# Pruning and re-basing semaphore waits in the attention pair pipeline and in the feed-forward and expert chunk pipeline

A Trainium2 kernel in raw Bass, reviewed for correctness before it was run.

## The reference

~~~python
import numpy as np
import jax
import jax.numpy as jnp
def _softmax(x, axis=-1):
    return jax.nn.softmax(x, axis=axis)
def _gelu(x):
    return jax.nn.gelu(x, approximate=True)
def _silu(x):
    return jax.nn.silu(x)
def _sigmoid(x):
    return jax.nn.sigmoid(x)
def _layernorm(x, axis=-1, eps=1e-05):
    m = jnp.mean(x, axis=axis, keepdims=True)
    v = jnp.var(x, axis=axis, keepdims=True)
    return (x - m) / jnp.sqrt(v + eps)
def _scatter_add(tgt, idx, src, axis=0):
    return tgt.at[idx].add(src)
def _segment_sum(src, seg, n):
    return jax.ops.segment_sum(src, seg, n)
kernel_name = 'mk_seq_preln_d2_jaxref_r8_4a1d2a'
def setup_inputs(seed: int=0):
    np.random.seed(seed)
    _w = jnp.asarray
    def _L0_attn_setup():
        import math
        import jax, jax.numpy as jnp
        import numpy as np
        NUM_HEADS = 16
        NUM_BUCKETS = 32
        def _relative_position_bucket(relative_position):
            num_buckets = NUM_BUCKETS
            n = jnp.maximum(-relative_position, 0)
            max_exact = num_buckets // 2
            is_small = n < max_exact
            n_safe = jnp.maximum(n, 1).astype(jnp.float32)
            val_if_large = max_exact + (jnp.log(n_safe / max_exact) / math.log(num_buckets / max_exact) * (num_buckets - max_exact)).astype(jnp.int32)
            val_if_large = jnp.minimum(val_if_large, num_buckets - 1)
            return jnp.where(is_small, n, val_if_large)
        key = jax.random.key(seed)
        ks = jax.random.split(key, 8)
        B, S, D = (2, 256, 128)
        s = 1.0 / math.sqrt(D)
        return {'hidden_states': jax.random.normal(ks[0], (B, S, D), jnp.float32), 'Wq': jax.random.normal(ks[1], (D, D), jnp.float32) * s, 'bq': jnp.zeros((D,), jnp.float32), 'Wk': jax.random.normal(ks[2], (D, D), jnp.float32) * s, 'bk': jnp.zeros((D,), jnp.float32), 'Wv': jax.random.normal(ks[3], (D, D), jnp.float32) * s, 'bv': jnp.zeros((D,), jnp.float32), 'rel_bias': jax.random.normal(ks[4], (NUM_BUCKETS, NUM_HEADS), jnp.float32) * 0.02}
    _L0_attn_in = _L0_attn_setup()
    def _L0_ffn_setup():
        import jax, jax.numpy as jnp
        import numpy as np
        DIM = 128
        def _reference_tuple_inner(x, W_r, W_k, W_v, mu_r, mu_k):
            B, T, C = x.shape
            x_prev = jnp.concatenate([jnp.zeros((B, 1, C), x.dtype), x[:, :-1, :]], axis=1)
            xr = mu_r * x + (1.0 - mu_r) * x_prev
            xk = mu_k * x + (1.0 - mu_k) * x_prev
            r = jax.nn.sigmoid(jnp.einsum('btc,dc->btd', xr, W_r))
            k = jnp.einsum('btc,dc->btd', xk, W_k)
            k_act = jnp.square(jax.nn.relu(k))
            out = r * jnp.einsum('btc,dc->btd', k_act, W_v)
            new_state = x[:, -1, :]
            return (out, new_state)
        key = jax.random.key(seed)
        ks = jax.random.split(key, 6)
        B, T, C = (8, 256, DIM)
        x = jax.random.normal(ks[0], (B, T, C), dtype=jnp.float32)
        s = 1.0 / np.sqrt(C)
        W_r = jax.random.uniform(ks[1], (C, C), jnp.float32, -s, s)
        W_k = jax.random.uniform(ks[2], (C, C), jnp.float32, -s, s)
        W_v = jax.random.uniform(ks[3], (C, C), jnp.float32, -s, s)
        mu_r = jax.random.uniform(ks[4], (C,), jnp.float32)
        mu_k = jax.random.uniform(ks[5], (C,), jnp.float32)
        return {'x': x, 'W_r': W_r, 'W_k': W_k, 'W_v': W_v, 'mu_r': mu_r, 'mu_k': mu_k}
    _L0_ffn_in = _L0_ffn_setup()
    def _L1_attn_setup():
        import jax, jax.numpy as jnp
        import numpy as np
        L, B, D, FF = (512, 4, 128, 512)
        EPS = 1e-05
        def layer_norm(x, w, b):
            mu = jnp.mean(x, axis=-1, keepdims=True)
            var = jnp.var(x, axis=-1, keepdims=True)
            return (x - mu) * jax.lax.rsqrt(var + EPS) * w + b
        def spiral_conv(h, lmlg, theta, last_conv_init):
            seq_len = h.shape[0]
            gamma = jnp.exp(-jnp.exp(lmlg))
            c = gamma * jnp.exp(1j * theta.astype(jnp.complex64))
            n = jnp.arange(seq_len)[:, None]
            filt = jnp.power(c[None, :], n)
            filt_fft = jnp.fft.fft(filt, n=2 * seq_len, axis=0)
            x_fft = jnp.fft.fft(h.astype(jnp.complex64), n=2 * seq_len, axis=0)
            conv = jnp.fft.ifft(filt_fft[:, None, :] * x_fft, axis=0)[:seq_len]
            last_conv = jax.lax.stop_gradient(jnp.broadcast_to(last_conv_init[None, :], (h.shape[1], h.shape[2]))).astype(jnp.complex64)
            conv_with_past = conv + last_conv[None, :, :] * filt[:, None, :] * c[None, None, :]
            return conv_with_past.real * h
        key = jax.random.key(seed)
        ks = jax.random.split(key, 10)
        return {'x': jax.random.normal(ks[0], (L, B, D), dtype=jnp.float32), 'lmlg': jax.random.normal(ks[1], (D,), dtype=jnp.float32), 'theta': jax.random.normal(ks[2], (D,), dtype=jnp.float32), 'last_conv_init': jax.random.normal(ks[3], (D,), dtype=jnp.float32), 'ln_w': jax.random.normal(ks[4], (D,), dtype=jnp.float32) * 0.1 + 1.0, 'ln_b': jax.random.normal(ks[5], (D,), dtype=jnp.float32) * 0.1, 'w1': jax.random.normal(ks[6], (D, FF), dtype=jnp.float32) / np.sqrt(D), 'b1': jax.random.normal(ks[7], (FF,), dtype=jnp.float32) * 0.02, 'w2': jax.random.normal(ks[8], (FF, D), dtype=jnp.float32) / np.sqrt(FF), 'b2': jax.random.normal(ks[9], (D,), dtype=jnp.float32) * 0.02}
    _L1_attn_in = _L1_attn_setup()
    def _L1_ffn_setup():
        import jax, jax.numpy as jnp
        import numpy as np
        DIM = 128
        HIDDEN = 352
        NUM_EXPERTS = 8
        TOP_K = 2
        BATCH, SEQ = (4, 256)
        key = jax.random.key(seed)
        ks = jax.random.split(key, 5)
        x = jax.random.normal(ks[0], (BATCH, SEQ, DIM), dtype=jnp.float32)
        gate_w = jax.random.normal(ks[1], (NUM_EXPERTS, DIM), dtype=jnp.float32) * 0.02
        w1 = jax.random.normal(ks[2], (NUM_EXPERTS, HIDDEN, DIM), dtype=jnp.float32) * 0.02
        w3 = jax.random.normal(ks[3], (NUM_EXPERTS, HIDDEN, DIM), dtype=jnp.float32) * 0.02
        w2 = jax.random.normal(ks[4], (NUM_EXPERTS, DIM, HIDDEN), dtype=jnp.float32) * 0.02
        return {'x': x, 'gate_w': gate_w, 'w1': w1, 'w3': w3, 'w2': w2}
    _L1_ffn_in = _L1_ffn_setup()
    _d = {'L0_attn_hidden_states': _L0_attn_in['hidden_states'], 'L0_attn_Wq': _L0_attn_in['Wq'], 'L0_attn_bq': _L0_attn_in['bq'], 'L0_attn_Wk': _L0_attn_in['Wk'], 'L0_attn_bk': _L0_attn_in['bk'], 'L0_attn_Wv': _L0_attn_in['Wv'], 'L0_attn_bv': _L0_attn_in['bv'], 'L0_attn_rel_bias': _L0_attn_in['rel_bias'], 'L0_ffn_W_r': _L0_ffn_in['W_r'], 'L0_ffn_W_k': _L0_ffn_in['W_k'], 'L0_ffn_W_v': _L0_ffn_in['W_v'], 'L0_ffn_mu_r': _L0_ffn_in['mu_r'], 'L0_ffn_mu_k': _L0_ffn_in['mu_k'], 'L1_attn_lmlg': _L1_attn_in['lmlg'], 'L1_attn_theta': _L1_attn_in['theta'], 'L1_attn_last_conv_init': _L1_attn_in['last_conv_init'], 'L1_attn_ln_w': _L1_attn_in['ln_w'], 'L1_attn_ln_b': _L1_attn_in['ln_b'], 'L1_attn_w1': _L1_attn_in['w1'], 'L1_attn_b1': _L1_attn_in['b1'], 'L1_attn_w2': _L1_attn_in['w2'], 'L1_attn_b2': _L1_attn_in['b2'], 'L1_ffn_gate_w': _L1_ffn_in['gate_w'], 'L1_ffn_w1': _L1_ffn_in['w1'], 'L1_ffn_w3': _L1_ffn_in['w3'], 'L1_ffn_w2': _L1_ffn_in['w2']}
    _x0 = _d['L0_attn_hidden_states']
    _d['L0_attn_hidden_states'] = jax.random.normal(jax.random.fold_in(jax.random.key(seed), 1), (2, 1024, 128), dtype=_x0.dtype)
    del _x0
    return _d
def reference(L0_attn_hidden_states, L0_attn_Wq, L0_attn_bq, L0_attn_Wk, L0_attn_bk, L0_attn_Wv, L0_attn_bv, L0_attn_rel_bias, L0_ffn_W_r, L0_ffn_W_k, L0_ffn_W_v, L0_ffn_mu_r, L0_ffn_mu_k, L1_attn_lmlg, L1_attn_theta, L1_attn_last_conv_init, L1_attn_ln_w, L1_attn_ln_b, L1_attn_w1, L1_attn_b1, L1_attn_w2, L1_attn_b2, L1_ffn_gate_w, L1_ffn_w1, L1_ffn_w3, L1_ffn_w2):
    def _L0_attn_ref(hidden_states, Wq, bq, Wk, bk, Wv, bv, rel_bias):
        import math
        import jax, jax.numpy as jnp
        import numpy as np
        NUM_HEADS = 16
        NUM_BUCKETS = 32
        def _relative_position_bucket(relative_position):
            num_buckets = NUM_BUCKETS
            n = jnp.maximum(-relative_position, 0)
            max_exact = num_buckets // 2
            is_small = n < max_exact
            n_safe = jnp.maximum(n, 1).astype(jnp.float32)
            val_if_large = max_exact + (jnp.log(n_safe / max_exact) / math.log(num_buckets / max_exact) * (num_buckets - max_exact)).astype(jnp.int32)
            val_if_large = jnp.minimum(val_if_large, num_buckets - 1)
            return jnp.where(is_small, n, val_if_large)
        B, S, D = hidden_states.shape
        H = NUM_HEADS
        dh = D // H
        q = (hidden_states @ Wq + bq).reshape(B, S, H, dh)
        k = (hidden_states @ Wk + bk).reshape(B, S, H, dh)
        v = (hidden_states @ Wv + bv).reshape(B, S, H, dh)
        scores = jnp.einsum('bqhd,bkhd->bhqk', q, k) / math.sqrt(dh)
        ctx_pos = jnp.arange(S)[:, None]
        mem_pos = jnp.arange(S)[None, :]
        buckets = _relative_position_bucket(mem_pos - ctx_pos)
        bias = rel_bias[buckets]
        bias = jnp.transpose(bias, (2, 0, 1))
        scores = scores + bias[None]
        attn = jax.nn.softmax(scores, axis=-1)
        context = jnp.einsum('bhqk,bkhd->bqhd', attn, v).reshape(B, S, D)
        return context
    def _L0_ffn_ref(x, W_r, W_k, W_v, mu_r, mu_k):
        import jax, jax.numpy as jnp
        import numpy as np
        DIM = 128
        def _reference_tuple_inner(x, W_r, W_k, W_v, mu_r, mu_k):
            B, T, C = x.shape
            x_prev = jnp.concatenate([jnp.zeros((B, 1, C), x.dtype), x[:, :-1, :]], axis=1)
            xr = mu_r * x + (1.0 - mu_r) * x_prev
            xk = mu_k * x + (1.0 - mu_k) * x_prev
            r = jax.nn.sigmoid(jnp.einsum('btc,dc->btd', xr, W_r))
            k = jnp.einsum('btc,dc->btd', xk, W_k)
            k_act = jnp.square(jax.nn.relu(k))
            out = r * jnp.einsum('btc,dc->btd', k_act, W_v)
            new_state = x[:, -1, :]
            return (out, new_state)
        return _reference_tuple_inner(x, W_r, W_k, W_v, mu_r, mu_k)[0]
    def _L1_attn_ref(x, lmlg, theta, last_conv_init, ln_w, ln_b, w1, b1, w2, b2):
        import jax, jax.numpy as jnp
        import numpy as np
        L, B, D, FF = (512, 4, 128, 512)
        EPS = 1e-05
        def layer_norm(x, w, b):
            mu = jnp.mean(x, axis=-1, keepdims=True)
            var = jnp.var(x, axis=-1, keepdims=True)
            return (x - mu) * jax.lax.rsqrt(var + EPS) * w + b
        def spiral_conv(h, lmlg, theta, last_conv_init):
            seq_len = h.shape[0]
            gamma = jnp.exp(-jnp.exp(lmlg))
            c = gamma * jnp.exp(1j * theta.astype(jnp.complex64))
            n = jnp.arange(seq_len)[:, None]
            filt = jnp.power(c[None, :], n)
            filt_fft = jnp.fft.fft(filt, n=2 * seq_len, axis=0)
            x_fft = jnp.fft.fft(h.astype(jnp.complex64), n=2 * seq_len, axis=0)
            conv = jnp.fft.ifft(filt_fft[:, None, :] * x_fft, axis=0)[:seq_len]
            last_conv = jax.lax.stop_gradient(jnp.broadcast_to(last_conv_init[None, :], (h.shape[1], h.shape[2]))).astype(jnp.complex64)
            conv_with_past = conv + last_conv[None, :, :] * filt[:, None, :] * c[None, None, :]
            return conv_with_past.real * h
        h = layer_norm(x, ln_w, ln_b)
        x = spiral_conv(h, lmlg, theta, last_conv_init) + x
        h = layer_norm(x, ln_w, ln_b)
        h = jax.nn.silu(h @ w1 + b1) @ w2 + b2
        return x + h
    def _L1_ffn_ref(x, gate_w, w1, w3, w2):
        import jax, jax.numpy as jnp
        import numpy as np
        DIM = 128
        HIDDEN = 352
        NUM_EXPERTS = 8
        TOP_K = 2
        BATCH, SEQ = (4, 256)
        orig_shape = x.shape
        xf = x.reshape(-1, x.shape[-1])
        T = xf.shape[0]
        E, K = (gate_w.shape[0], TOP_K)
        scores = jax.nn.softmax(xf @ gate_w.T, axis=-1)
        expert_weights, expert_indices = jax.lax.top_k(scores, K)
        expert_weights = expert_weights / jnp.sum(expert_weights, axis=-1, keepdims=True)
        x_rep = jnp.repeat(xf, K, axis=0)
        flat_idx = expert_indices.reshape(-1)
        y = jnp.zeros_like(x_rep)
        for e in range(E):
            m = (flat_idx == e)[:, None]
            xe = jnp.where(m, x_rep, 0.0)
            h = jax.nn.silu(xe @ w1[e].T) * (xe @ w3[e].T)
            out = h @ w2[e].T
            y = y + jnp.where(m, out, 0.0)
        y = jnp.sum(y.reshape(T, K, -1) * expert_weights[..., None], axis=1)
        return y.reshape(orig_shape)
    x = L0_attn_hidden_states
    x = x + _L0_attn_ref(_layernorm(x, axis=-1), L0_attn_Wq, L0_attn_bq, L0_attn_Wk, L0_attn_bk, L0_attn_Wv, L0_attn_bv, L0_attn_rel_bias)
    x = x + _L0_ffn_ref(_layernorm(x, axis=-1), L0_ffn_W_r, L0_ffn_W_k, L0_ffn_W_v, L0_ffn_mu_r, L0_ffn_mu_k)
    x = x + _L1_attn_ref(_layernorm(x, axis=-1), L1_attn_lmlg, L1_attn_theta, L1_attn_last_conv_init, L1_attn_ln_w, L1_attn_ln_b, L1_attn_w1, L1_attn_b1, L1_attn_w2, L1_attn_b2)
    x = x + _L1_ffn_ref(_layernorm(x, axis=-1), L1_ffn_gate_w, L1_ffn_w1, L1_ffn_w3, L1_ffn_w2)
    return x
_drawn_inputs = setup_inputs
def setup_inputs(seed=0):
    import zlib
    import numpy as np
    out = dict(_drawn_inputs(seed))
    spreads = {'L0_attn_bq': (0.0, 0.774), 'L0_attn_bk': (0.0, 0.8), 'L0_attn_bv': (0.0, 0.1)}
    factors = {'L0_attn_rel_bias': 8.0,
     'L0_ffn_W_r': 2.864,
     'L0_ffn_mu_r': 5.726,
     'L1_attn_b1': 8.0,
     'L1_attn_b2': 6.997,
     'L1_ffn_gate_w': 8.0,
     'L1_ffn_w1': 8.0,
     'L1_ffn_w3': 8.0,
     'L1_ffn_w2': 8.0}
    for name, (base, spread) in spreads.items():
        noise = np.random.default_rng([zlib.crc32(name.encode()), seed]).standard_normal(out[name].shape)
        drawn = base * np.exp(spread * noise) if base else spread * noise
        out[name] = jnp.asarray(drawn.astype(out[name].dtype))
    for name, factor in factors.items():
        out[name] = (out[name] * factor).astype(out[name].dtype)
    return out
~~~

## The kernel before

This version passed the check below.

Parts that the change does not touch are left out, as marked.

~~~python
import concourse.bass as bass
from concourse import mybir
from concourse.alu_op_type import AluOpType as ALU
from contextlib import ExitStack
import numpy as np
F32 = mybir.dt.float32
F32R = mybir.dt.float32r
U32 = mybir.dt.uint32
ACT = mybir.ActivationFunctionType
AX = mybir.AxisListType
B, S, D = 2, 1024, 128
H = 16
DH = D // H
NB = 32
NBLK = S // 128
PAIRS = B * H // 2
BAND = 32
EPS = 1e-5
DIAG, EDGE, STEP = 0, 256, 416
WCOLS = 544
ROW_STEP = 32
ROW_MAX = 46
# ... lines 23 to 34 left out
def step_rows():
    rows = np.zeros((16, S), np.float32)
    for r in range(1, NBLK):
        rows[2 * (r - 1):2 * r, :128 * r] = 1
    rows[14:16] = 1
# ... lines 40 to 58 left out
def attention_block(nc, ctx, io, X, CTXH, ID, later_loads, loaded):
    (x, Wq, bq, Wk, bk, Wv, bv, rel, ident_d, flip_d, sel_d, rows_d) = io
    def dram(name, shape):
        return nc.dram_tensor(name, shape, F32, kind="Internal").ap()
    QD, KD = dram("q_parts", (2, B * D, S)), dram("k_parts", (2, B * D, S))
    LD = dram("step_values", (2 * H, 16, S))
    WD = dram("bias_vectors", (2 * H, 3, WCOLS))
    MD = dram("row_maxima", (PAIRS, 2, 2, S))
    def sb(name, shape, dt=F32):
        return ctx.enter_context(nc.sbuf_tensor("sb_" + name, shape, dt))
    def pb(name, shape):
        return ctx.enter_context(nc.psum_tensor(name, shape, F32))
    def sem(name):
        return ctx.enter_context(nc.semaphore(name))
    XT = sb("xn_T", [128, B * S])
    XN = sb("xn", [128, 2, 4, D])
    WQ, WK, WV = sb("wq", [D, D]), sb("wk", [D, D]), sb("wv", [D, D])
    BQ, BK, BV = sb("bq_col", [D, 1]), sb("bk_col", [D, 1]), sb("bv_rows", [128, D])
    REL, SEL = sb("rel", [NB, 2 * H]), sb("sel", [NB, WCOLS])
    FLIP, FLIPR = sb("flip", [128, 128]), sb("flip_r", [128, 128], F32R)
    ROWS = sb("rows", [48, S])
    W3 = sb("bias_w", [2 * H, 3, WCOLS])
    ZERO = sb("zeros", [128, 1024])
    VH = sb("v_by_pair", [128, PAIRS, NBLK, 16])
    QF, KF = sb("q_full", [128, 512]), sb("k_full", [128, 512])
    QP, KP = sb("q_hi_lo", [128, 2, 2, 512]), sb("k_hi_lo", [128, 2, 2, 512])
    ST, MV = sb("ln_stats", [128, 4, 6]), sb("ln_mv", [128, 4, 2])
    VE, RSTD, MHALF = sb("ln_ve", [128, 4]), sb("ln_rstd", [128, 4]), sb("minus_half", [128, 4])
    QO, KO = sb("q_operand", [128, 3, 2, S], F32R), sb("k_operand", [128, 3, 2, S], F32R)
    TT = sb("bias_tables", [128, 3, 2, 3, 160], F32R)
    VB = sb("v_operand", [128, 3, 2, NBLK, 32])
    P = sb("probs", [128, 2, 2, S])
    SC = sb("band_scores", [128, 2, 160])
    MX = sb("max_parts", [128, 3, 2, NBLK, 3])
    M, MHL, MR = sb("row_max", [128, 2, NBLK]), sb("max_hi_lo", [128, 2, 2, NBLK]), sb("max_rows", [32, 128])
    CT, RC = sb("context_T", [128, 512]), sb("inv_sum", [128, 4, 4])
    PA = [pb(f"psA{n}", [128, S]) for n in range(2)]
    PB = [pb(f"psB{n}", [128, 512]) for n in range(2)]
    PV, PM = pb("psV", [128, 512]), pb("psM", [128, 512])
    names = ("w_in zero_ready half_ready x_ve x_rstd xn_ready xt_psum xt_ready q_psum k_psum v_psum qk_read v_read "
             "qk_split w_psum w_ready w_out step_out rows_ready flip_ready vb_zero vb_ready a_ready a_used "
             "b_ready exp_done pv_done evac_done max_parts max_psum max_rows max_out max_in ctx_psum ctx_used "
             "zeroed m_step r_step own_v").split()
    s = {n: sem(n) for n in names}
# ... lines 103 to 105 left out
    LOADS = 11
    AHEAD = 5
# ... lines 108 to 122 left out
    def _(sp):
# ... lines 124 to 137 left out
        sp.wait_ge(s["step_out"], 64)
        for r in range(1, NBLK):
            sp.dma_start(LD[:, 2 * (r - 1):2 * r, 128 * r:128 * r + 128],
                         W3[:, 1:3, STEP:STEP + 128]).then_inc(s["step_out"], 16)
# ... lines 142 to 168 left out
                         ).then_inc(s["max_in"], 16)
        for out in qk_out:
            sp.wait_ge(out, 16 * 8)
        sp.wait_ge(s["w_out"], 16)
        sp.wait_ge(s["step_out"], 16 * (4 + 7))
        sp.wait_ge(s["rows_ready"], 3)
        load(Pair(0, 0))
        load(Pair(0, 1))
        maxima(Pair(0, 0))
        def do_pair(p, first=False, left=2):
            if left == 2:
                if not first:
                    sp.wait_ge(s["b_ready"], p.n * 32)
                load(p + 2)
            if left:
                maxima(p + 1)
        steady(sp, do_pair)
    @block.gpsimd
    def _(pool):
        pool.memset(MHALF[:], -0.5).then_inc(s["half_ready"], 1)
        pool.memset(ZERO[:], 0.0).then_inc(s["zero_ready"], 1)
        pool.wait_ge(s["half_ready"], 1)
        for c in range(4):
            pool.wait_ge(s["x_ve"], c + 1)
            pool.tensor_tensor(RSTD[:], VE[:], MHALF[:], ALU.pow).then_inc(s["x_rstd"], 1)
            if c == 0:
                pool.memset(QO[:].bitcast(U32), 0).then_inc(s["zeroed"], 1)
                pool.memset(KO[:].bitcast(U32), 0).then_inc(s["zeroed"], 1)
        pool.memset(VB[:], 0.0).then_inc(s["vb_zero"], 1)
        pool.wait_ge(s["vb_zero"], 1)
        pool.memset(VB[:, :, :, :, DH:DH + 1], 1.0).then_inc(s["vb_zero"], 1)
        pool.wait_ge(s["v_read"], 4)
        pool.wait_ge(s["vb_zero"], 2)
        def values(p):
            for a in range(2):
                pool.tensor_copy(VB[:, p.set, a, :, 0:DH],
                                 VH[:, bass.ds(p.n, 1), :, a * DH:a * DH + DH].rearrange("p o n c -> p (o n) c")
                                 ).then_inc(s["vb_ready"], 1)
        values(Pair(0, 0))
        def do_pair(p, first=False, left=2):
            if left:
                if not first:
                    pool.wait_ge(s["pv_done"], (p.n - 1) * NBLK)
                values(p + 1)
        steady(pool, do_pair)
    @block.scalar
    def _(act):
        for c in range(4):
            act.wait_ge(s["xt_psum"], c + 1)
            nc.scalar.copy(XT[:, 512 * c:512 * c + 512], PM[:]).then_inc(s["xt_ready"], 1)
            if c == 0:
                act.wait_ge(s["w_psum"], 1)
                nc.scalar.copy(W3[:, 0, :], PA[0][0:2 * H, 0:WCOLS]).then_inc(s["w_ready"], 1)
        def max_copy(p):
            act.wait_ge(s["max_psum"], p.n + 1)
            act.wait_ge(s["max_out"], p.n * 16)
            nc.scalar.copy(MR[:], PM[0:32, 0:128]).then_inc(s["max_rows"], 1)
        def evacuate(p):
            act.wait_ge(s["pv_done"], p.n * NBLK + NBLK)
            act.wait_ge(s["ctx_psum"], p.n)
            nc.scalar.copy(CT[:], PV[:]).then_inc(s["evac_done"], 1)
        max_copy(Pair(0, 0))
        def do_pair(p, first=False, left=2):
            for j in range(2 * NBLK):
                kb, a = j // 2, j % 2
                for half in range(2):
                    act.wait_ge(s["b_ready"], p.n * 32 + (2 * j + half + 1))
                    if half == 0 and a == 0 and not (first and kb < 2):
                        act.wait_ge(s["pv_done"], p.n * NBLK + (kb - 1))
                    nc.scalar.activation(P[:, kb % 2, a, half * 512:half * 512 + 512], PB[half][:],
                                         ACT.Exp).then_inc(s["exp_done"], 1)
                if j == 1 and not first:
                    evacuate(p + -1)
                if j == 2 * NBLK - AHEAD + 1 and left:
                    max_copy(p + 1)
        steady(act, do_pair)
        evacuate(Pair(0, 15))
    @block.tensor
    def _(pe):
        for c in range(4):
            pe.wait_ge(s["xn_ready"], 4 * c + 4)
            if c == 0:
                pe.wait_ge(s["w_in"], 16 * 12)
            else:
                pe.wait_ge(s["xt_ready"], c)
            for n in range(4):
                ins = nc.tensor.transpose(PM[:, 128 * n:128 * n + 128], XN[:, c % 2, n, :], ID[:])
            ins.then_inc(s["xt_psum"], 1)
            pe.wait_ge(s["xt_ready"], c + 1)
            if c:
                pe.wait_ge(s["qk_read"], 2 * c)
            xt = XT[:, 512 * c:512 * c + 512]
            nc.tensor.matmul(PB[0][:], WQ[:], xt, start=True, stop=True).then_inc(s["q_psum"], 1)
            nc.tensor.matmul(PB[1][:], WK[:], xt, start=True, stop=True).then_inc(s["k_psum"], 1)
            if c:
                pe.wait_ge(s["v_read"], c)
            for n in range(4):
                ins = nc.tensor.matmul(PV[:, 128 * n:128 * n + 128], xt[:, 128 * n:128 * n + 128], WV[:],
                                       start=True, stop=True)
            ins.then_inc(s["v_psum"], 1)
            if c == 0:
                for at in (0, 512):
# ... lines 271 to 273 left out
        def scores(p, t):
            a, qb = t // NBLK, t % NBLK
            if t == 0:
                pe.wait_ge(ops_in[p.set], p.use * (16 * LOADS) + 16 * LOADS)
# ... lines 278 to 284 left out
        def scores_T(p, j, half, first):
            kb, a = j // 2, j % 2
            n = 2 * j + half
            if not (first and n < 2):
                pe.wait_ge(s["exp_done"], p.n * 32 + (n - 1))
            lo, hi = half * 512, half * 512 + 512
# ... lines 291 to 299 left out
        def values(p, kb):
# ... lines 301 to 305 left out
            for a in range(2):
                for half in range(2):
                    g = 32 * (2 * a + half)
                    ins = nc.tensor.matmul(PV[g:g + 32, :], VB[:, p.set, a, kb, :],
                                           P[:, kb % 2, a, half * 512:half * 512 + 512],
                                           start=kb == 0, stop=kb == NBLK - 1, tile_position=(0, g))
            ins.then_inc(s["pv_done"], 1)
        def max_transpose(p):
            pe.wait_ge(s["max_parts"], p.n + 1)
# ... lines 315 to 318 left out
        def context_transpose(p):
            pe.wait_ge(s["evac_done"], p.n + 1)
            if p.r < PAIRS - 1:
                pe.wait_ge(s["max_rows"], p.n + 2)
            else:
                pe.wait_ge(s["ctx_used"], p.n)
            for c in range(4):
                ins = nc.tensor.transpose(PM[:, 128 * c:128 * c + 128], CT[:, 128 * c:128 * c + 128], ID[:])
            ins.then_inc(s["ctx_psum"], 1)
        pe.wait_ge(s["rows_ready"], 3)
        pe.wait_ge(s["flip_ready"], 1)
# ... lines 330 to 337 left out
        def do_pair(p, first=False, left=2):
            for j in range(2 * NBLK):
                t = j + AHEAD
                if t < 16 and left:
                    scores(p + 1, t)
                if t >= 16 and left == 2:
                    scores(p + 2, t - 16)
                if j == 0:
                    pe.wait_ge(s["max_in"], p.n * 16 + 16)
                for half in range(2):
                    scores_T(p, j, half, first)
                if j == 0 and not first:
                    values(p + -1, NBLK - 1)
                if j % 2 == 0 and j:
                    values(p, j // 2 - 1)
                if j == 3 and not first:
                    context_transpose(p + -1)
                if j == 2 * NBLK - AHEAD + 1 and left:
                    max_transpose(p + 1)
        steady(pe, do_pair)
        values(Pair(0, 15), NBLK - 1)
        context_transpose(Pair(0, 15))
    @block.vector
    def _(dve):
# ... lines 362 to 417 left out
        def tile_max(p, t):
            a, qb = t // NBLK, t % NBLK
            left, right = 128 * qb - BAND, 128 * qb + 128
            ps, mx = PA[t % 2], MX[:, p.set, a, qb, :]
# ... lines 422 to 424 left out
            if qb:
                nc.vector.tensor_reduce(mx[:, 0:1], ps[:, 0:left], AX.X, ALU.max)
            if qb < NBLK - 1:
                nc.vector.tensor_reduce(mx[:, 2:3], ps[:, right:S], AX.X, ALU.max)
            c0 = max(left, 0)
# ... lines 430 to 443 left out
        def context(p):
            view = PM[:].rearrange("p (c a h w) -> p a h c w", c=4, a=2, h=2)
            dve.wait_ge(s["ctx_psum"], p.n + 1)
            nc.vector.reciprocal(RC[:].rearrange("p c g -> p g c"),
                                 PM[:].rearrange("p (c g w) -> p g c w", c=4, g=4)[:, :, :, DH]
# ... lines 449 to 465 left out
        def do_pair(p, first=False, left=2):
            for j in range(2 * NBLK):
                t = j + AHEAD
                if t < 16 and left:
                    tile_max(p + 1, t)
                    if t == 15:
                        pair_max(p + 1)
                if t >= 16 and left == 2:
                    if t == 16:
                        q = p + 2
                        dve.wait_ge(ops_in[q.set], q.use * (16 * LOADS) + 16 * LOADS)
                    tile_max(p + 2, t - 16)
                if j == 4 and not first:
                    context(p + -1)
        steady(dve, do_pair)
        context(Pair(0, 15))
FF = 512
NE, HID = 8, 352
MROWS = (128, 128, 96)
CH = 4
PARTS = 3 * NE
def tail_weights(nc, ctx, w):
    def sb(name, shape):
        return ctx.enter_context(nc.sbuf_tensor("wt_" + name, shape, F32))
    t = {"r": sb("r", [D, D]), "k": sb("k", [D, D]), "v": sb("v", [D, D]),
         "mu": sb("mu", [D, 2]), "rows": sb("rows", [128, 6, D]), "l1": sb("l1", [D, FF]), "b1": sb("b1", [128, 4]),
         "l2": sb("l2", [128, 4, D]), "gate": sb("gate", [D, NE]), "iota": sb("iota", [128, NE]),
         "w1": sb("w1", [D, NE, HID]), "w3": sb("w3", [D, NE, HID]), "w2": sb("w2", [128, NE, 3, D])}
    loads = [(t["r"][:], w["W_r"]), (t["k"][:], w["W_k"]), (t["v"][:], w["W_v"]),
             (t["mu"][:, 0:1], w["mu_r"].rearrange("(p o) -> p o", o=1)),
# ... lines 496 to 505 left out
def tail_block(nc, ctx, t, n_loads, loaded, ident, X, CTXH, out):
    def sb(name, shape, dt=F32):
        return ctx.enter_context(nc.sbuf_tensor("t_" + name, shape, dt))
    def pb(name):
        return ctx.enter_context(nc.psum_tensor(name, [128, 512], F32))
    names = ("own_c own_p own_r own_g gamma angle cosine gap gap_exp ve rstd xn1 t1 xnt mixed r_psum k_psum sig relu ka v_psum y_done acc_done "
             "h2 t2 h2t up_hid hid l2_psum x3 xm t3 xmt logits up_u up_v silu hm down added stored half").split()
    s = {n: ctx.enter_context(nc.semaphore("t_" + n)) for n in names}
    X1, X2, X3, XN = sb("x1", [128, 4, D]), sb("x2", [128, 4, D]), sb("x3", [128, 4, D]), sb("xn", [128, 4, D])
    ST, MV, VE, RSTD = sb("st", [128, 4, 6]), sb("mv", [128, 4, 5]), sb("ve", [128, 4]), sb("rstd", [128, 4])
    MHALF, MEAN, HOLD = sb("mhalf", [128, 4]), sb("mean", [128, 4]), sb("hold", [128, 2])
    XNT = sb("xnt", [128, 2, 257])
    MU1 = sb("mu1", [128, 2])
    TMP, XR, XK = sb("tmp", [128, 2, 256]), sb("xr", [128, 2, 256]), sb("xk", [128, 2, 256])
    KR, KA, RS = sb("kr", [128, 512]), sb("ka", [128, 512]), sb("rs", [128, 4, D])
    A, HH, U, Y, ACC = (sb(n, [128, 4, D]) for n in ("a", "h", "u", "y", "acc"))
    H2T, HIDT, XMT = sb("h2t", [128, 512]), sb("hidt", [128, 4, 512]), sb("xmt", [128, 512])
    CR, CI, CI2 = sb("cr", [128, D]), sb("ci", [128, D]), sb("ci2", [128, D])
    W1, W2, W4, W5 = (sb(f"work{n}", [128, D]) for n in range(4))
    LG, M8, I8, IF = sb("lg", [128, 4, 8]), sb("m8", [128, 4, 8]), sb("i8", [128, 4, 8], U32), sb("if", [128, 4, 2])
    DL, EX, SM, RW, EW = (sb(n, [128, 4]) for n in ("dl", "ex", "sm", "rw", "ew"))
    E1, E2, G = sb("e1", [128, 4, NE]), sb("e2", [128, 4, NE]), sb("g", [128, 4, NE])
    SU, HM = sb("su", [128, 2, 512]), sb("hm", [128, 2, 3, 512])
    OUT = sb("out", [128, 4, D])
    PU, PVV, PY = [pb("pu0"), pb("pu1")], [pb("pv0"), pb("pv1")], [pb("py0"), pb("py1")]
    R0, R1 = pb("pr0"), pb("pr1")
    LMLG, THETA, INIT, LNW, LNB, B2 = (t["rows"][:, n, :] for n in range(6))
    def wide(row):
        return row.rearrange("p (o d) -> p o d", o=1).to_broadcast([128, 4, D])
    def wide2(row):
        return row.rearrange("p (o d) -> p o d", o=1).to_broadcast([128, 2, D])
    NORMS = 5
    out_v = out.rearrange("b (n p) d -> p b n d", p=128)
    block = ctx.enter_context(nc.Block())
    def run(eng, before, part, after):
        for k in range(PARTS):
            part(-1, k, False, True)
        before(0)
        with eng.Fori(0, CH - 1) as c:
            for k in range(PARTS):
                part(c, k, True, True)
            after(c)
            before(c + 1)
        for k in range(PARTS):
            part(CH - 1, k, True, False)
        after(CH - 1)
    @block.sync
    def _(sp):
        with sp.Fori(0, CH) as c:
            sp.wait_ge(s["added"], c * NE + (NE + 2))
            for b in range(B):
                sp.dma_start(out_v[:, b, bass.ds(2 * c, 2), :], OUT[:, 2 * b:2 * b + 2, :]).then_inc(s["stored"], 16)
        sp.wait_ge(s["stored"], CH * 32)
    @block.gpsimd
    def _(pool):
        pool.memset(MHALF[:], -0.5).then_inc(s["half"], 1)
        pool.wait_ge(s["half"], 1)
        def rstd(c, n):
            pool.wait_ge(s["ve"], c * NORMS + (n + 1))
            pool.tensor_tensor(RSTD[:], VE[:], MHALF[:], ALU.pow).then_inc(s["rstd"], 1)
        def chunk(c):
            for n in range(4):
                rstd(c, n)
            pool.wait_ge(s["y_done"], c + 1)
            pool.wait_ge(s["x3"], c)
            pool.tensor_tensor(ACC[:], X2[:], Y[:], ALU.add).then_inc(s["own_p"], 1)
            pool.wait_ge(s["own_p"], c + 1)
            pool.tensor_tensor(ACC[:], ACC[:], wide(B2), ALU.add).then_inc(s["acc_done"], 1)
            rstd(c, 4)
        with pool.Fori(0, CH) as c:
            chunk(c)
    @block.scalar
    def _(act):
        act.wait_ge(loaded, 16 * n_loads)
        nc.scalar.activation(W1[:], LMLG, ACT.Exp).then_inc(s["gamma"], 1)
        act.wait_ge(s["gamma"], 1)
        nc.scalar.activation(W2[:], W1[:], ACT.Exp, scale=-1.0).then_inc(s["gamma"], 1)
        act.wait_ge(s["angle"], 1)
        nc.scalar.activation(W5[:], W4[:], ACT.Sin, scale=float(2 * np.pi)).then_inc(s["cosine"], 1)
        def part(c, k, moe, pre):
            if moe:
                n = c * PARTS + (k + 1)
                rows = MROWS[k % 3]
                act.wait_ge(s["up_u"], n)
                act.wait_ge(s["hm"], n)
                nc.scalar.activation(SU[0:rows, k % 2, :], PU[k % 2][0:rows, :], ACT.Silu).then_inc(s["silu"], 1)
            if pre:
                d = c + 1
                if k == 2:
                    act.wait_ge(s["t1"], d + 1)
                    act.wait_ge(s["mixed"], d)
                    nc.scalar.copy(XNT[:, :, 1:257], R0[:].rearrange("p (b t) -> p b t", b=2)).then_inc(s["xnt"], 1)
                if k == 4:
                    act.wait_ge(s["k_psum"], d + 1)
                    nc.scalar.activation(KR[:], R0[:], ACT.Relu).then_inc(s["relu"], 1)
                    act.wait_ge(s["r_psum"], d + 1)
                    nc.scalar.activation(RS[:].rearrange("p g d -> p (g d)"), R1[:], ACT.Sigmoid).then_inc(s["sig"], 1)
                if k == 12:
                    act.wait_ge(s["t2"], d + 1)
                    nc.scalar.copy(H2T[:], R1[:]).then_inc(s["h2t"], 1)
                if k in (13, 15):
                    for m in (k - 13, k - 12):
                        act.wait_ge(s["up_hid"], d * 4 + (m + 1))
                        if m == 0:
                            act.wait_ge(s["l2_psum"], d)
                        nc.scalar.activation(HIDT[:, m, :], (R0, R1)[m % 2][:], ACT.Silu, bias=t["b1"][:, m:m + 1]
                                             ).then_inc(s["hid"], 1)
        def to_experts(c):
            act.wait_ge(s["t3"], c + 1)
            nc.scalar.copy(XMT[:], R1[:]).then_inc(s["xmt"], 1)
            act.wait_ge(s["gap"], c + 1)
            nc.scalar.activation(EX[:], DL[:], ACT.Exp).then_inc(s["gap_exp"], 1)
        act.sem_inc(s["silu"], 2)
        run(act, to_experts, part, lambda c: None)
    @block.tensor
    def _(pe):
        pe.wait_ge(loaded, 16 * n_loads)
        def transpose4(src, dst, done):
            for g in range(4):
                ins = nc.tensor.transpose(dst[:, 128 * g:128 * g + 128], src[:, g, :], ident[:])
            ins.then_inc(done, 1)
        def down(c, e):
            pe.wait_ge(s["hm"], c * PARTS + (3 * e + 3 + 2))
            pe.wait_ge(s["added"], c * NE + (e + 1))
            for g in range(4):
                for m, rows in enumerate(MROWS):
                    ins = nc.tensor.matmul(PY[e % 2][:, 128 * g:128 * g + 128],
                                           HM[0:rows, e % 2, m, 128 * g:128 * g + 128], t["w2"][0:rows, e, m, :],
                                           start=m == 0, stop=m == 2)
            ins.then_inc(s["down"], 1)
        def part(c, k, moe, pre):
            e, m = k // 3, k % 3
            if moe:
# ... lines 639 to 646 left out
                nc.tensor.matmul(PVV[k % 2][0:rows, :], t["w3"][:, e, 128 * m:128 * m + rows], XMT[:],
                                 start=True, stop=True).then_inc(s["up_v"], 1)
                if m == 2 and e:
                    down(c, e - 1)
            if pre:
                d = c + 1
# ... lines 653 to 664 left out
                if k == 6:
                    pe.wait_ge(s["ka"], d + 1)
                    for g in range(4):
                        ins = nc.tensor.matmul(R0[:, 128 * g:128 * g + 128], KA[:, 128 * g:128 * g + 128], t["v"][:],
                                               start=True, stop=True)
                    ins.then_inc(s["v_psum"], 1)
                if k == 12:
                    pe.wait_ge(s["sig"], d + 1)
                    pe.wait_ge(s["h2"], d + 1)
                    transpose4(XN, R1, s["t2"])
                if k in (13, 15):
                    for m in (k - 13, k - 12):
                        if m == 0:
                            pe.wait_ge(s["h2t"], d + 1)
                        if m >= 2:
                            pe.wait_ge(s["hid"], d * 4 + (m - 1))
                        nc.tensor.matmul((R0, R1)[m % 2][:], t["l1"][:, 128 * m:128 * m + 128], H2T[:],
                                         start=True, stop=True).then_inc(s["up_hid"], 1)
                if k == 17:
                    pe.wait_ge(s["hid"], d * 4 + 4)
                    for g in range(4):
                        for m in range(4):
                            ins = nc.tensor.matmul(R0[:, 128 * g:128 * g + 128], HIDT[:, m, 128 * g:128 * g + 128],
                                                   t["l2"][:, m, :], start=m == 0, stop=m == 3)
                    ins.then_inc(s["l2_psum"], 1)
                if k == 23:
                    pe.wait_ge(s["xm"], d + 1)
                    transpose4(XN, R1, s["t3"])
        def after(c):
            down(c, NE - 1)
        def to_experts(c):
            pe.wait_ge(s["xmt"], c + 1)
            for g in range(4):
                ins = nc.tensor.matmul(R0[:, 8 * g:8 * g + 8], XMT[:, 128 * g:128 * g + 128], t["gate"][:],
                                       start=True, stop=True)
            ins.then_inc(s["logits"], 1)
        run(pe, to_experts, part, after)
    @block.vector
    def _(dve):
        V = nc.vector
        dve.sem_inc(s["hm"], 2)
        dve.sem_inc(s["added"], 2)
        dve.wait_ge(loaded, 16 * n_loads)
        own = Chain(dve, s["own_c"])
        own.mark(V.tensor_scalar(W4[:], THETA, float(0.5 / np.pi), 0.25, ALU.mult, ALU.add))
        own.mark(V.tensor_scalar(MU1[:], t["mu"][:], -1.0, 1.0, ALU.mult, ALU.add))
        own.mark(V.memset(XNT[:, :, 0:1], 0.0))
        own.settle()
        ROUND = float(1.5 * 2 ** 23)
        own.mark(V.tensor_scalar(W5[:], W4[:], ROUND, ROUND, ALU.add, ALU.subtract))
        own.settle()
        own.mark(V.tensor_tensor(W5[:], W4[:], W5[:], ALU.subtract))
        own.settle()
        V.tensor_scalar(W4[:], W5[:], 0.4999999, -0.4999999, ALU.min, ALU.max).then_inc(s["angle"], 1)
        dve.wait_ge(s["gamma"], 2)
        dve.wait_ge(s["cosine"], 1)
        own.mark(V.tensor_tensor(CR[:], W2[:], W5[:], ALU.mult))
        own.mark(V.tensor_tensor(W1[:], W2[:], W2[:], ALU.mult))
        own.mark(V.tensor_tensor(W4[:], W5[:], W5[:], ALU.mult))
        own.settle()
        own.mark(V.tensor_tensor(CI[:], CR[:], INIT, ALU.mult))
        own.mark(V.tensor_scalar(W2[:], W4[:], 2.0, -1.0, ALU.mult, ALU.add))
        own.mark(V.tensor_tensor(W5[:], W1[:], INIT, ALU.mult))
        own.settle()
        own.mark(V.tensor_tensor(CI2[:], W5[:], W2[:], ALU.mult))
        own.settle()
        PRE_MARKS, ROUTE_MARKS = 69, 18
        def stats(ch, src):
            for g in range(4):
                ch.mark(V.bn_stats(ST[:, g, :], src[:, g, :]))
            ch.settle()
            ch.mark(V.tensor_tensor(MV[:, :, 0], ST[:, :, 1], ST[:, :, 4], ALU.add))
            ch.mark(V.tensor_tensor(MV[:, :, 1], ST[:, :, 1], ST[:, :, 4], ALU.subtract))
            ch.mark(V.tensor_tensor(MV[:, :, 2], ST[:, :, 2], ST[:, :, 5], ALU.add))
            ch.settle()
            ch.mark(V.tensor_scalar(MEAN[:], MV[:, :, 0], 0.5, None, ALU.mult))
            ch.mark(V.scalar_tensor_tensor(MV[:, :, 3], MV[:, :, 1], 0.25, MV[:, :, 1], ALU.mult, ALU.mult))
            ch.mark(V.tensor_scalar(MV[:, :, 4], MV[:, :, 2], 1.0 / D, EPS, ALU.mult, ALU.add))
            ch.settle()
            V.tensor_tensor(VE[:], MV[:, :, 3], MV[:, :, 4], ALU.add).then_inc(s["ve"], 1)
        def normed(c, n, src, dst):
            dve.wait_ge(s["rstd"], c * NORMS + (n + 1))
            for g in range(4):
                ins = V.tensor_scalar(dst[:, g, :], src[:, g, :], MEAN[:, g:g + 1], RSTD[:, g:g + 1],
                                      ALU.subtract, ALU.mult)
            return ins
        pres = {}
        def pre_step(d, k):
# ... lines 753 to 755 left out
            if k == 0:
                for b in range(B):
                    x = X[:, bass.ds(NBLK * b + 2 * d, 2), :].rearrange("p n (h w) -> p n h w", w=16)
                    a = CTXH[:, NBLK * b:NBLK * b + 8, bass.ds(2 * d, 2), :].rearrange("p h n w -> p n h w")
                    ch.mark(V.tensor_tensor(X1[:, 2 * b:2 * b + 2, :].rearrange("p n (h w) -> p n h w", w=16),
                                            x, a, ALU.add))
# ... lines 762 to 819 left out
            if k == 18:
                dve.wait_ge(s["l2_psum"], d + 1)
                dve.wait_ge(s["acc_done"], d + 1)
                V.tensor_tensor(X3[:], ACC[:], R0[:].rearrange("p (g d) -> p g d", g=4), ALU.add
                                ).then_inc(s["x3"], 1)
                dve.wait_ge(s["x3"], d + 1)
                stats(ch, X3)
            if k == 19:
                normed(d, 4, X3, XN).then_inc(s["xm"], 1)
            if k == 23:
                pres["n"] = ch.k
        def gates(c):
            ch = Chain(dve, s["own_g"], c * ROUTE_MARKS)
            dve.wait_ge(s["logits"], c + 1)
            ch.mark(V.tensor_copy(LG[:], R0[:, 0:32].rearrange("p (g e) -> p g e", g=4)))
            ch.settle()
            V.memset(HOLD[:, 0:1], 0.0)
            for g in range(4):
                ch.mark(V.max(M8[:, g, :], LG[:, g, :]))
            ch.settle()
            V.memset(HOLD[:, 1:2], 0.0)
            for g in range(4):
                ch.mark(V.max_index(I8[:, g, :], M8[:, g, :], LG[:, g, :]))
            V.tensor_tensor(DL[:], M8[:, :, 1], M8[:, :, 0], ALU.subtract).then_inc(s["gap"], 1)
            ch.settle()
            ch.mark(V.tensor_copy(IF[:], I8[:, :, 0:2]))
            ch.settle()
            iota = t["iota"][:].rearrange("p (o e) -> p o e", o=1).to_broadcast([128, 4, NE])
            for n, eq in enumerate((E1, E2)):
                ch.mark(V.tensor_tensor(eq[:], iota, IF[:, :, n:n + 1].to_broadcast([128, 4, NE]), ALU.is_equal))
            dve.wait_ge(s["gap_exp"], c + 1)
            ch.mark(V.tensor_scalar(SM[:], EX[:], 1.0, None, ALU.add))
            ch.settle()
            ch.mark(V.reciprocal(RW[:], SM[:]))
            ch.settle()
            ch.mark(V.tensor_tensor(EW[:], EX[:], RW[:], ALU.mult))
            ch.settle()
            for eq, w in ((E1, RW), (E2, EW)):
                ch.mark(V.tensor_tensor(eq[:], eq[:], w[:].rearrange("p (g o) -> p g o", o=1)
                                        .to_broadcast([128, 4, NE]), ALU.mult))
            ch.settle()
            ch.mark(V.tensor_tensor(G[:], E1[:], E2[:], ALU.add))
            ch.settle()
            assert ch.k == ROUTE_MARKS, ch.k
        def add_expert(c, e):
            dve.wait_ge(s["down"], c * NE + (e + 1))
            if e:
                dve.wait_ge(s["added"], c * NE + (e + 2))
            else:
                dve.wait_ge(s["stored"], c * 32)
            for g in range(4):
                ins = V.scalar_tensor_tensor(OUT[:, g, :], PY[e % 2][:, 128 * g:128 * g + 128], G[:, g, e:e + 1],
                                             (OUT if e else X3)[:, g, :], ALU.mult, ALU.add)
            ins.then_inc(s["added"], 1)
        def part(c, k, moe, pre):
            e, m = k // 3, k % 3
            if moe:
                n = c * PARTS + (k + 1)
                rows = MROWS[m]
                dve.wait_ge(s["silu"], n + 2)
                dve.wait_ge(s["up_v"], n)
                if m == 0:
                    if e >= 2:
                        dve.wait_ge(s["down"], c * NE + (e - 1))
                    else:
                        dve.wait_ge(s["down"], c * NE)
                V.tensor_tensor(HM[0:rows, e % 2, m, :], SU[0:rows, k % 2, :], PVV[k % 2][0:rows, :], ALU.mult
                                ).then_inc(s["hm"], 1)
                if m == 2 and e:
                    add_expert(c, e - 1)
            if pre:
                pre_step(c + 1, k)
        run(dve, gates, part, lambda c: add_expert(c, NE - 1))
        assert pres["n"] == PRE_MARKS, pres["n"]
def program(nc, a, out):
    ctx = ExitStack()
    with ctx:
        X = ctx.enter_context(nc.sbuf_tensor("x", [128, B * NBLK, D], F32))
        CTXH = ctx.enter_context(nc.sbuf_tensor("context", [128, PAIRS, NBLK, 16], F32))
        ID = ctx.enter_context(nc.sbuf_tensor("sb_ident", [128, 128], F32))
        loaded = ctx.enter_context(nc.semaphore("loaded"))
        weights, loads = tail_weights(nc, ctx, a)
        with ExitStack() as attn:
            attention_block(nc, attn, [a[n] for n in ("x", "Wq", "bq", "Wk", "bk", "Wv", "bv", "rel", "ident",
                                                      "flip", "sel", "rows")], X, CTXH, ID, loads, loaded)
        with ExitStack() as tail:
            tail_block(nc, tail, weights, len(loads), loaded, ID, X, CTXH, out)
def kernel(**inputs):
    import numpy as _np
    import concourse.bacc as _bacc
    from concourse import mybir as _mybir
    from concourse.bass_utils import run_bass_kernel_spmd as _run
    g = inputs
    arrays = {
        "x": g["L0_attn_hidden_states"], "Wq": g["L0_attn_Wq"], "bq": g["L0_attn_bq"], "Wk": g["L0_attn_Wk"],
        "bk": g["L0_attn_bk"], "Wv": g["L0_attn_Wv"], "bv": g["L0_attn_bv"], "rel": g["L0_attn_rel_bias"],
        "W_r": g["L0_ffn_W_r"].T, "W_k": g["L0_ffn_W_k"].T, "W_v": g["L0_ffn_W_v"].T,
        "mu_r": g["L0_ffn_mu_r"], "mu_k": g["L0_ffn_mu_k"],
        "lmlg": g["L1_attn_lmlg"], "theta": g["L1_attn_theta"], "init": g["L1_attn_last_conv_init"],
        "ln_w": g["L1_attn_ln_w"], "ln_b": g["L1_attn_ln_b"], "l1_w1": g["L1_attn_w1"], "b1": g["L1_attn_b1"].reshape(4, 128).T,
        "l1_w2": g["L1_attn_w2"], "b2": g["L1_attn_b2"],
        "gate_w": g["L1_ffn_gate_w"].T, "w1": g["L1_ffn_w1"].transpose(2, 0, 1),
        "w3": g["L1_ffn_w3"].transpose(2, 0, 1), "w2": g["L1_ffn_w2"].transpose(0, 2, 1),
        "ident": _np.eye(128, dtype=_np.float32), "flip": _np.eye(128, dtype=_np.float32)[::-1],
        "sel": bias_selectors(), "rows": step_rows(), "iota": _np.arange(NE, dtype=_np.float32),
    }
    arrays = {f"in_{n}": _np.ascontiguousarray(a) for n, a in arrays.items()}
    nc = _bacc.Bacc("TRN2", target_bir_lowering=False, num_devices=1)
    aps = {n[3:]: nc.dram_tensor(n, a.shape, _mybir.dt.from_np(a.dtype), kind="ExternalInput").ap()
           for n, a in arrays.items()}
    out = nc.dram_tensor("out", (B, S, D), F32, kind="ExternalOutput").ap()
# ... lines 931 to 934 left out
~~~

## The change

The change trims waits that other waits on the same engine already imply: the `ctx_psum` wait before the context evacuation, the `x3` wait before GpSimd rebuilds `ACC`, and the `down` wait for the first two experts of a chunk. It also gives `stored` an initial credit of 16 from the Vector engine and moves both of its waits up by 16. The GpSimd wait before refilling `VB` moves one step later in the `pv_done` count. Arithmetic and layouts stay the same.

~~~diff
--- before.py
+++ after.py
@@ -207,9 +207,9 @@
         values(Pair(0, 0))
         def do_pair(p, first=False, left=2):
             if left:
                 if not first:
-                    pool.wait_ge(s["pv_done"], (p.n - 1) * NBLK)
+                    pool.wait_ge(s["pv_done"], (p.n - 1) * NBLK + 1)
                 values(p + 1)
         steady(pool, do_pair)
     @block.scalar
     def _(act):
@@ -224,9 +224,8 @@
             act.wait_ge(s["max_out"], p.n * 16)
             nc.scalar.copy(MR[:], PM[0:32, 0:128]).then_inc(s["max_rows"], 1)
         def evacuate(p):
             act.wait_ge(s["pv_done"], p.n * NBLK + NBLK)
-            act.wait_ge(s["ctx_psum"], p.n)
             nc.scalar.copy(CT[:], PV[:]).then_inc(s["evac_done"], 1)
         max_copy(Pair(0, 0))
         def do_pair(p, first=False, left=2):
             for j in range(2 * NBLK):
@@ -554,9 +553,9 @@
         with sp.Fori(0, CH) as c:
             sp.wait_ge(s["added"], c * NE + (NE + 2))
             for b in range(B):
                 sp.dma_start(out_v[:, b, bass.ds(2 * c, 2), :], OUT[:, 2 * b:2 * b + 2, :]).then_inc(s["stored"], 16)
-        sp.wait_ge(s["stored"], CH * 32)
+        sp.wait_ge(s["stored"], CH * 32 + 16)
     @block.gpsimd
     def _(pool):
         pool.memset(MHALF[:], -0.5).then_inc(s["half"], 1)
         pool.wait_ge(s["half"], 1)
@@ -566,9 +565,8 @@
         def chunk(c):
             for n in range(4):
                 rstd(c, n)
             pool.wait_ge(s["y_done"], c + 1)
-            pool.wait_ge(s["x3"], c)
             pool.tensor_tensor(ACC[:], X2[:], Y[:], ALU.add).then_inc(s["own_p"], 1)
             pool.wait_ge(s["own_p"], c + 1)
             pool.tensor_tensor(ACC[:], ACC[:], wide(B2), ALU.add).then_inc(s["acc_done"], 1)
             rstd(c, 4)
@@ -703,8 +701,9 @@
     def _(dve):
         V = nc.vector
         dve.sem_inc(s["hm"], 2)
         dve.sem_inc(s["added"], 2)
+        dve.sem_inc(s["stored"], 16)
         dve.wait_ge(loaded, 16 * n_loads)
         own = Chain(dve, s["own_c"])
         own.mark(V.tensor_scalar(W4[:], THETA, float(0.5 / np.pi), 0.25, ALU.mult, ALU.add))
         own.mark(V.tensor_scalar(MU1[:], t["mu"][:], -1.0, 1.0, ALU.mult, ALU.add))
@@ -865,9 +864,9 @@
             dve.wait_ge(s["down"], c * NE + (e + 1))
             if e:
                 dve.wait_ge(s["added"], c * NE + (e + 2))
             else:
-                dve.wait_ge(s["stored"], c * 32)
+                dve.wait_ge(s["stored"], c * 32 + 16)
             for g in range(4):
                 ins = V.scalar_tensor_tensor(OUT[:, g, :], PY[e % 2][:, 128 * g:128 * g + 128], G[:, g, e:e + 1],
                                              (OUT if e else X3)[:, g, :], ALU.mult, ALU.add)
             ins.then_inc(s["added"], 1)
@@ -877,13 +876,10 @@
                 n = c * PARTS + (k + 1)
                 rows = MROWS[m]
                 dve.wait_ge(s["silu"], n + 2)
                 dve.wait_ge(s["up_v"], n)
-                if m == 0:
-                    if e >= 2:
-                        dve.wait_ge(s["down"], c * NE + (e - 1))
-                    else:
-                        dve.wait_ge(s["down"], c * NE)
+                if m == 0 and e >= 2:
+                    dve.wait_ge(s["down"], c * NE + (e - 1))
                 V.tensor_tensor(HM[0:rows, e % 2, m, :], SU[0:rows, k % 2, :], PVV[k % 2][0:rows, :], ALU.mult
                                 ).then_inc(s["hm"], 1)
                 if m == 2 and e:
                     add_expert(c, e - 1)
~~~

## The check

The check is the build for the chip, then a run in the instruction-level simulator with its race detector on. The run must end, and the outputs must be finite and agree with the reference within bounds. The ways it can end:

A. it passes
B. a data race: two accesses to the same memory (SBUF, PSUM or DRAM) that nothing orders, a PSUM bank conflict among them
C. a semaphore race: a wait that different increments can meet, or an increment or clear that is not ordered with a wait and can change what the wait sees
D. deadlock or hang: instructions wait on each other for ever, whether the build finds the cycle, the simulator stops, or the run times out
E. NaN or inf turns up in an output or on the way
F. wrong values: finite, but they differ from the reference by more than the check allows
G. a read of memory that was never written or still holds another tile's data, or an access out of bounds
H. the build refuses the kernel: no space, an operand or instruction that the hardware rules do not allow, or a check of the builder such as low-precision accumulation
I. the chip stops the program with an error

## The review, before the run

Each edit touches ordering only, so the question is whether every hazard still has an edge.

**`CT`, written by `evacuate(p)` on ScalarE, read by `context_transpose` on TensorE.** The write must follow the transposes of pair p-1. The remaining line is `act.wait_ge(s["pv_done"], p.n * NBLK + NBLK)`. Its last increment comes from `values(p, 7)`, issued at j == 0 of `do_pair(p+1)`, or after `steady` for pair 15. `context_transpose(p-1)` is issued at j == 3 of `do_pair(p)`, which is earlier in the TensorE stream. Matmuls complete in program order (the Trainium skill, "TensorE: Matmul & The Clock Gate"). The code already relies on this across groups: SP reloads operands on `b_ready` alone, although `scores` also reads them. The removed wait was implied.

**`PV` and `PM`.** The `PV` read still waits for all eight `pv_done` steps of the pair. `PM` is guarded by `max_rows`, `max_psum` and `ctx_used`, and the removed wait carried none of that.

**`VB`, three sets.** `values(p + 1)` overwrites the set of pair p-2, which needs `pv_done` at (p.n-1)*8. The new threshold is one higher, so it also asks for `values(p-1, 0)`. That matmul needs `vb_ready` of pair p-1, which GpSimd supplied in `do_pair(p-2)` or, for pair 0, before `steady`. At p.n = 1 it waits for 1, supplied by pair 0 from the preloaded values. There is no cycle.

**`ACC`, written by GpSimd in chunk c, read by VectorE for `X3` of chunk c-1.** VectorE executes `dve.wait_ge(s["x3"], d + 1)` at k == 18 of chunk d. The `y_done` of chunk d+1 comes later in the same stream; its line is not shown. So `pool.wait_ge(s["y_done"], c + 1)` carries the `x3` edge. GpSimd's own second add into `ACC` is covered too, because VectorE waited for `acc_done` before `X3`.

**`HM[e % 2]` for e = 0 and 1.** The previous readers are `down(c-1, 6)` and `down(c-1, 7)`. `after(c-1)` runs `add_expert(c-1, 7)`, which waits `down >= (c-1)*8 + 8 = c*8` before any `part(c, ...)`. This also holds for the final chunk, since `after(CH-2)` is inside the loop. At c = 0 the old threshold was zero. For e >= 2 the wait remains.

**`stored`.** This place deserves the least trust, because an engine and DMAs now increment one semaphore.
- VectorE adds 16, and each chunk adds two DMAs of 16. The waits at e = 0 are 16, 48, 80 and 112. The final SP wait is 4*32 + 16 = 144, exactly the total.
- At c = 0 only VectorE's own 16 can meet the wait. SP issues the first DMA after `added >= 10`: 2 initial plus 8 adds that follow the wait and `dve.sem_inc(s["stored"], 16)` in program order.
- At c = 1, 48 needs the credit and both DMAs of chunk 0. Chunk 1's DMAs need `added` at 18, so they cannot contribute. Later trips repeat this.
- The DMA page advises a dedicated semaphore that is zero at first DMA use ("DMA: Bandwidth & Descriptors"). Every threshold is a multiple of 16 and demands all increments issued so far, so no partial completion can satisfy one. What remains is a tool rule against mixed producers, which nothing shown states. `hm`, `added` and `silu` already use `sem_inc` credits, though with the same engine as later producer.

**`OUT`.** The first write of chunk c follows the full store of chunk c-1; the store follows all eight adds. Unchanged in substance.

**Shapes, numerics, initialisation.** No operand, dtype or instruction of arithmetic changes. `PRE_MARKS` and `ROUTE_MARKS` count only `Chain` marks, and none was added or removed.

Chances: A 0.86, B 0.04, C 0.05, D 0.02, E 0.00, F 0.01, G 0.00, H 0.02, I 0.00.

Forecast: A

## The result

The version passed the check.

## Which parts matter

Each of these was run through the same check:

- the change without its part at lines 211 to 211 (from `pool.wait_ge(s["pv_done"], (p.n - 1) * NBLK)`) of the kernel before: passed the check
- the change without its part at lines 228 to 228 (from `act.wait_ge(s["ctx_psum"], p.n)`) of the kernel before: passed the check
- the change without its part at lines 869 to 885 (from `dve.wait_ge(s["stored"], c * 32)`) of the kernel before: failed with a semaphore race ("SemaphoreRace: DVE (I-5351) waits for semaphore $189 t_stored >= 32, which can be met by SP (I-4083) (incremented it to 32) and also by SP (I-4088) (incremented it to 48): on hardware the wait may pass after either.")

## Why

The riskiest place is `stored`, and the left-out run decides it. `dve.sem_inc(s["stored"], 16)` shifts every value by 16, and each chunk adds two stores of 16. The `stored` wait in `add_expert`, now `dve.wait_ge(s["stored"], c * 32 + 16)`, asks for 16, 48, 80 and 112. Each is the full count issued before that chunk's stores. The store of chunk c cannot count early, because SP waits for `s["added"]` at `c * NE + (NE + 2)`, and the eight adds follow the wait. The final `sp.wait_ge(s["stored"], CH * 32 + 16)` is 144, the exact total.

The run without the part at lines 869 to 885 keeps the credit and puts the wait back to `c * 32`. The tool then reports `t_stored >= 32`, met by a store that brings it to 32 and also by one that brings it to 48. A threshold of 32 is c = 1, and 16 + 16 = 32 and 32 + 16 = 48 are the two stores of chunk 0. One store alone would open the wait while the other might still be reading `OUT`.

Two other slips in the same group were not run:
- Leaving out the credit would make VectorE wait for 16 at c = 0. That wait stands before the adds, and SP's store stands after its wait on `added`, so neither would move.
- Leaving the final wait at `CH * 32` would let SP finish with one 16 of the last pair still missing.

`CT` and `ctx_psum`: `evacuate(p)` keeps `act.wait_ge(s["pv_done"], p.n * NBLK + NBLK)`. TensorE issues `values(p, 7)` at j == 0 of the next pair, or after `steady`. That is after `context_transpose(p-1)` at j == 3 of pair p. Matmuls finish in issue order, so the removed wait was implied. The run that keeps it also passed.

`VB`: there are three sets, and `values(p + 1)` reuses that of pair p-2. The old count `(p.n - 1) * NBLK` already covered its readers, and the run with the old threshold passed. The extra 1 asks for the first `values` step of pair p-1, whose operand GpSimd supplied earlier, so no cycle arises.

`ACC` and `x3`: GpSimd ends each chunk with `rstd(c, 4)`, which waits for `ve` at `c * NORMS + 5`. That count comes from `stats(ch, X3)`, which VectorE starts only after `dve.wait_ge(s["x3"], d + 1)`. The next chunk's write into `ACC` therefore follows the read of it. Moving that `rstd` above the adds of its own chunk would deadlock instead: its count needs `stats(ch, X3)`, which VectorE reaches only after its wait on `acc_done` (not run).

`HM` for e = 0 and 1: `after(c-1)` runs `add_expert(c-1, 7)`, which waits for `down` at `(c-1)*8 + 8 = c*8`. `run` places `after(c)` before the next chunk's parts, the last chunk included. A change to that order would need this edge checked again.

The left-out part at lines 869 to 885 covers the `stored` wait and the `down` edit together, and the tool names only `stored`. No run isolates the `down` edit, the `x3` edit, the credit or the final wait. The pass with all of them is the evidence for those.

## On a chip

The pass does not settle how `stored` behaves on a chip: the Trainium skill ("DMA: Bandwidth & Descriptors") says that a DMA semaphore must be 0 at its first DMA use, and here it is already 16. The code's thresholds demand every increment issued so far, so a partial completion cannot meet one. Nothing shown says whether the starting value matters beyond that count.

## The review in hindsight

The forecast of A was right. The deciding step was the count on `stored`: thresholds 16, 48, 80, 112 and 144, set against one credit and two stores of 16 per chunk. The review called this the place that deserves the least trust, and the run without its wait part is the only one of the three that failed, with a semaphore race.

One step was weaker than it needed to be. For `ACC` the review wrote "`pool.wait_ge(s["y_done"], c + 1)` carries the `x3` edge" and admitted that the line producing `y_done` is not shown. A proof that leans less on left-out lines stood in the printed code. `chunk` ends with `rstd(c, 4)`, whose `ve` count comes from `stats(ch, X3)`, and that is issued after `dve.wait_ge(s["x3"], d + 1)`. GpSimd therefore cannot reach the next write of `ACC` before `X3` is done.

The reasoning on `CT`, `VB` and `HM` agrees with the pass. The runs without the first two parts also passed, which fits the reading that the removed `ctx_psum` wait was redundant and the extra 1 on `pv_done` harmless.

## What to carry to other kernels

When a semaphore gets a starting credit, every wait that is to mean the same event as before must move by the same amount, and for a DMA semaphore the rule that it be 0 at its first DMA use must be weighed first; a wait left behind can be met by the first of two stores, as the failed run shows. On a semaphore that DMAs increment with no order between them, recount each threshold against all increments that can have been issued by the time it is met, and check that it asks for the full total, since DMA completions may come in any order. When a wait is removed, name the remaining wait on the same engine that implies it, and trace that wait back to the point where the old event had already been seen.
